# A change to a kernel

A Trainium2 kernel in raw Bass. Each change is traced through the code before it is run; then its result is given, and at the end why.

## The inputs

From the reference program:

~~~python
kernel_name = 'mk_seq_preln_d1_jaxref_r4_46033b'
_drawn_inputs = setup_inputs
def setup_inputs(seed: int=0):
    np.random.seed(seed)
    _w = jnp.asarray
    def _L0_attn_setup():
        import jax, jax.numpy as jnp
        import numpy as np
        D = 512
        H = 16
        HD = D // H
        key = jax.random.key(seed)
        k1, k2, k3 = jax.random.split(key, 3)
        x = jax.random.normal(k1, (2, 512, D), dtype=jnp.float32)
        Wqkv = jax.random.normal(k2, (D, 3 * D), dtype=jnp.float32) * D ** (-0.5)
        Wo = jax.random.normal(k3, (D, D), dtype=jnp.float32) * D ** (-0.5)
        return {'x': x, 'Wqkv': Wqkv, 'Wo': Wo}
    _L0_attn_in = _L0_attn_setup()
    def _L0_ffn_setup():
        import jax, jax.numpy as jnp
        import numpy as np
        D_MODEL = 512
        HIDDEN = int(2 * D_MODEL * 4 / 3)
        def ternary_quant(w):
            s = jnp.mean(jnp.abs(w))
            q = jnp.clip(jnp.round(w / s), -1.0, 1.0) * s
            return w + jax.lax.stop_gradient(q - w)
        key = jax.random.key(seed)
        k0, k1, k2, k3 = jax.random.split(key, 4)
        x = jax.random.normal(k0, (4, 1024, D_MODEL), dtype=jnp.float32)
        std_in = 1.0 / np.sqrt(D_MODEL)
        std_h = 1.0 / np.sqrt(HIDDEN)
        w1 = jax.random.uniform(k1, (HIDDEN, D_MODEL), jnp.float32, -std_in, std_in)
        w3 = jax.random.uniform(k2, (HIDDEN, D_MODEL), jnp.float32, -std_in, std_in)
        w2 = jax.random.uniform(k3, (D_MODEL, HIDDEN), jnp.float32, -std_h, std_h)
        return {'x': x, 'w1': w1, 'w3': w3, 'w2': w2}
    _L0_ffn_in = _L0_ffn_setup()
    _d = {'L0_attn_x': _L0_attn_in['x'], 'L0_attn_Wqkv': _L0_attn_in['Wqkv'], 'L0_attn_Wo': _L0_attn_in['Wo'], 'L0_ffn_w1': _L0_ffn_in['w1'], 'L0_ffn_w3': _L0_ffn_in['w3'], 'L0_ffn_w2': _L0_ffn_in['w2']}
    _x0 = _d['L0_attn_x']
    _d['L0_attn_x'] = jax.random.normal(jax.random.fold_in(jax.random.key(seed), 1), (4, 512, 512), dtype=_x0.dtype)
    del _x0
    return _d
def setup_inputs(seed=0):
    import zlib
    import numpy as np
    out = dict(_drawn_inputs(seed))
    spreads = {}
    factors = {}
    for name, (base, spread) in spreads.items():
        noise = np.random.default_rng([zlib.crc32(name.encode()), seed]).standard_normal(out[name].shape)
        drawn = base * np.exp(spread * noise) if base else spread * noise
        out[name] = jnp.asarray(drawn.astype(out[name].dtype))
    for name, factor in factors.items():
        out[name] = (out[name] * factor).astype(out[name].dtype)
    return out
~~~

## The kernel

This version passes the check below. Parts that the changes do not touch are left out, as marked.

~~~python
from contextlib import ExitStack
import math
import concourse.bass as bass
from concourse import mybir
F32 = mybir.dt.float32
F16 = mybir.dt.float16
ACT = mybir.ActivationFunctionType
ALU = mybir.AluOpType
AX_X = mybir.AxisListType.X
RMAX = bass.bass_isa.ReduceOp.max
RADD = bass.bass_isa.ReduceOp.add
P = 128
D = 512
S = 512
BATCHES = 4
HD = 32
HEADS = D // HD
HG = P // HD
GROUPS = HEADS // HG
KC = D // P
ST = S // P
HIDDEN = int(2 * D * 4 / 3)
HC = -(-HIDDEN // P)
HLAST = HIDDEN - (HC - 1) * P
EPS = 1e-5
NORM_SCALE = 16.0
WEIGHT_TOP = 64.0
QK_SHRINK = 1.0 / 128
V_SHRINK = 1.0 / 16
MAX_UNIT = 32768.0
MASK = 60000.0
# ... lines 32 to 41 left out
WEIGHTS = ("w1", "w3", "w2")
def order(attend, feed, prefetch, prepare):
    o = []
# ... lines 45 to 126 stand in the diff
LAST = order(False, True, False, False)
class Pass:
# ... lines 129 to 134 stand in the diff
    def slot(self, step):
        return (self.uses_before + self.uses[step]) % 2
# ... lines 137 to 144 stand in the diff
        k = self.halves_before + self.halves[step] + 1
        return k if isinstance(self.rounds, int) and self.rounds == 0 else self.rounds * MIDDLE_HALVES + k
# ... lines 147 to 152 stand in the diff
        run(Pass(MIDDLE, t, t - 1, [FIRST], t - 1))
    before = [FIRST] + [MIDDLE] * (BATCHES - 2)
    run(Pass(LAST_ATTENTION, BATCHES - 1, BATCHES - 2, before))
    run(Pass(LAST, None, BATCHES - 1, before + [LAST_ATTENTION]))
def build(nc, x, wqkv, wo, w1, w3, w2, out):
# ... lines 158 to 162 left out
    with ExitStack() as ctx:
# ... lines 164 to 167 left out
        def sem(name):
            return ctx.enter_context(nc.semaphore(name))
        wqkv_hi = sb("wqkv_hi", [P, KC, 3 * D], F16)
        wqkv_lo = sb("wqkv_lo", [P, KC, 3 * D], F16)
        wo_hi = sb("wo_hi", [P, KC, D], F16)
        wo_lo = sb("wo_lo", [P, KC, D], F16)
        t_up = {m: sb(f"{m}_ternary", [P, KC, HIDDEN], F16) for m in ("w1", "w3")}
        t_down = sb("w2_ternary", [P, HC, D], F16)
        ident = sb("ident", [P, P], F32)
        ident16 = sb("ident16", [P, P], F16)
        mask_rows = sb("mask_rows", [P, P], F16)
        mask_cols = sb("mask_cols", [P, P], F16)
        ones = sb("ones", [P, HD], F32)
        neg_half = sb("neg_half", [P, ST], F32)
        scalars = sb("scalars", [P, 32], F32)
        xn = sb("xn", [P, ST, D], F32)
        x_res = sb("x_res", [P, ST, D], F32)
        xt_hi = sb("xt_hi", [P, KC, S], F16)
        xt_lo = sb("xt_lo", [P, KC, S], F16)
        v_sb = sb("v_sb", [P, ST, D], F32)
        half_hi = sb("half_hi", [P, S], F16)
        half_lo = sb("half_lo", [P, S], F16)
        stack_of = [0, 1, 2, 0]
        q_stack = [sb(f"q_stack{i}", [P, HG, S], F16) for i in range(3)]
        k_stack = [sb(f"k_stack{i}", [P, HG, S], F16) for i in range(3)]
# ... lines 193 to 201 left out
        stats = {n: sb(f"{n}_stats", [P, ST, 6], F32) for n in "xy"}
        mean_var = {n: sb(f"{n}_mean_var", [P, ST, 2], F32) for n in "xy"}
        var_eps = {n: sb(f"{n}_var_eps", [P, ST], F32) for n in "xy"}
        rstd = {n: sb(f"{n}_rstd", [P, ST], F32) for n in "xy"}
        RAW = HC * D
# ... lines 207 to 213 left out
        yn = sb("yn", [P, ST, D], F32)
        wqkv_raw = late[:, 0:KC * 3 * D].rearrange("p (c n) -> p c n", c=KC)
        wo_raw = late[:, KC * 3 * D:KC * 4 * D].rearrange("p (c n) -> p c n", c=KC)
        raw_rows = late[:, 0:HC * D].rearrange("p (c n) -> p c n", c=HC)
        raw_down = late[:, 0:ST * HIDDEN].rearrange("p (c n) -> p c n", c=ST)
# ... lines 219 to 227 stand in the diff
        exp_scale, project_scale, down_scale, tanh_scale, tmp = 9, 10, 11, 12, 13
        abs_sum = {"w1": 14, "w3": 15, "w2": 16}
        abs_all = {"w1": 17, "w3": 18, "w2": 19}
        half_s = {"w1": 20, "w3": 21, "w2": 22}
        neg_half_s = {"w1": 23, "w3": 24, "w2": 25}
# ... lines 233 to 235 left out
        o_bank = psum("o_bank", [P, S], F32)
        sum_bank = psum("sum_bank", [P, S], F32)
        x_loaded = sem("x_loaded")
        res_loaded = [sem(f"res_loaded{i}") for i in range(ST)]
        wqkv_loaded = [sem(f"wqkv_loaded{i}") for i in range(KC)]
# ... lines 241 to 247 stand in the diff
        aggr_done = {n: sem(f"{n}_aggr_done") for n in "xy"}
        var_done = {n: sem(f"{n}_var_done") for n in "xy"}
        rstd_done = {n: sem(f"{n}_rstd_done") for n in "xy"}
        norm_done = {n: sem(f"{n}_norm_done") for n in "xy"}
        work_full = [sem(f"work_full{i}") for i in range(2)]
        work_free = [sem(f"work_free{i}") for i in range(2)]
        work_half = sem("work_half")
        score_full = sem("score_full")
        score_free = sem("score_free")
        max_ready = sem("max_ready")
# ... lines 258 to 263 stand in the diff
        o_hi_done = sem("o_hi_done")
        o_lo_done = sem("o_lo_done")
        tanh_done = sem("tanh_done")
        g_hi_done = sem("g_hi_done")
        g_lo_done = sem("g_lo_done")
        sp_passed, pool_passed, dve_passed = (sem(n) for n in ("sp_passed", "pool_passed", "dve_passed"))
        zeroed = sem("zeroed")
        consts_done = sem("consts_done")
        mask_scaled = sem("mask_scaled")
        part_max_done = sem("part_max_done")
        wmax_done = sem("wmax_done")
        reduced = sem("reduced")
        setup = sem("setup")
        weights_hi = sem("weights_hi")
        weights_split = sem("weights_split")
        pad_zeroed = sem("pad_zeroed")
        abs_summed = sem("abs_summed")
        below_done = sem("below_done")
        ternary_done = sem("ternary_done")
        turned = sem("turned")
        def count(b, per, k):
            return b * per + k
        block = ctx.enter_context(nc.Block())
        @block.sync
        def _(sp):
            def wait(semaphore, value):
                sp.wait_ge(semaphore, value)
                sp.sem_inc(sp_passed, 1)
# ... lines 292 to 294 left out
            sp.dma_start(wo_raw, wo_v).then_inc(wo_loaded, 16)
            for i in range(ST):
                sp.dma_start(x_res[:, i, :], x_v[0, :, i, :]).then_inc(res_loaded[i], 16)
            def x_load(ps):
                wait(work_full[ps.slot(("q", 0))], ps.use(("q", 0)))
# ... lines 300 to 306 stand in the diff
                use = ("max_row", g)
                wait(work_free[ps.slot(use)], ps.use(use))
                for j, src in enumerate((max_hi, max_lo)):
                    dst = q_stack[stack_of[g]][3 * HD + j:3 * HD + j + 1, :, :].rearrange("o h (t q) -> o (h t) q", q=P)
                    sp.dma_start(dst, src[:]).then_inc(max_placed[g], 16)
            def down(ps, i):
                use = ("down", i)
                wait(work_free[ps.slot(use)], ps.use(use))
                sp.dma_start(out_v[ps.ffn, :, i, :], x_res[:, i, :]).then_inc(out_stored[i], 16)
                if ps.att is not None:
                    wait(out_stored[i], count(ps.ffn, 16, 16))
                    sp.dma_start(x_res[:, i, :], x_v[ps.att, :, i, :]).then_inc(res_loaded[i], 16)
# ... lines 319 to 328 stand in the diff
                    sp.dma_start(raw_rows[:, 0:HC - 1, :],
                                 w_dram[m][0:(HC - 1) * P, :].rearrange("(c p) n -> p c n", p=P)).then_inc(raw_loaded, 16)
                    sp.dma_start(raw_rows[0:HLAST, HC - 1, :], w_dram[m][(HC - 1) * P:HIDDEN, :]).then_inc(raw_loaded, 16)
            def run(ps):
                for step in ps.steps:
# ... lines 334 to 347 left out
        def _(pool):
# ... lines 349 to 351 left out
            pool.memset(ones[:], 1.0).then_inc(consts_done, 1)
            pool.memset(neg_half[:], -0.5).then_inc(consts_done, 1)
            pool.wait_ge(zeroed, 3)
            for t in (ident, ident16):
                pool.affine_select(out=t[:], in_=t[:], compare_op=ALU.not_equal, fill=1.0, base=0,
# ... lines 357 to 371 stand in the diff
            all_reduce(womax_all, womax_all, RMAX)
            def select(ps, g, p):
                pairs = {2: 0, 4: 1}
# ... lines 375 to 396 left out
            def run(ps):
                for step in ps.steps:
                    if step[0] == "probs":
                        select(ps, step[1], step[2])
                    elif step[0] == "values":
# ... lines 402 to 421 stand in the diff
                act.activation(dst[:, :, i * P:(i + 1) * P], work[s][:].rearrange("p (c s) -> p c s", c=KC),
                               ACT.Copy).then_inc(work_half, 1)
            def qk(ps, step):
# ... lines 425 to 433 stand in the diff
                act.activation(v_sb[:, i, :], work[s][:], ACT.Copy, scale=V_SHRINK).then_inc(work_free[s], 1)
            def max_row(ps, step):
                s = ps.slot(step)
                act.wait_ge(work_full[s], ps.use(step))
                act.activation(max_hi[:], work[s][0:HG * ST, 0:P], ACT.Copy,
                               scale=1.0 / MAX_UNIT).then_inc(work_half, 1)
# ... lines 440 to 447 left out
            def gate(ps, step):
# ... lines 449 to 454 left out
                act.activation(sig[0:m, :], work[s][0:m, :], ACT.Tanh,
                               scale=scalars[0:m, tanh_scale:tanh_scale + 1]).then_inc(tanh_done, 1)
            def lin(ps, c):
                m, use = P if c < HC - 1 else HLAST, ("lin", c)
                act.wait_ge(work_free[ps.slot(use)], ps.use(use))
                act.activation(g_hi[0:m, c, :], g32[c % 2][0:m, :], ACT.Copy).then_inc(g_hi_done, 1)
# ... lines 461 to 466 stand in the diff
                act.activation(nat[:, 0:raw_n[m]], raw[m], ACT.Abs, accum_out=scalar(abs_sum[m])).then_inc(abs_summed, 1)
            def weight_turn(ps, step):
                _, m, c = step
                s, cols = ps.slot(step), P if c < HC - 1 else HLAST
                src = work[s][:, 0:256].bitcast(F16).rearrange("p (k c) -> p k c", k=KC)
                act.wait_ge(work_full[s], ps.use(step))
                if m == "w2":
                    dst = t_down[0:cols, c, :].rearrange("p (k c) -> p k c", k=KC)
                    act.activation(dst, src[0:cols, :, :], ACT.Copy).then_inc(work_free[s], 1)
                else:
# ... lines 477 to 484 stand in the diff
                    elif step[0] == "yt":
                        turned_high(ps, step, yt_hi, step[1])
# ... lines 487 to 506 left out
        def _(dve):
            steps_done = [0]
            def scalar_step(ins):
# ... lines 510 to 551 stand in the diff
                                  apply_absolute_value=True).then_inc(wmax_done, 1)
                dve.wait_ge(reduced, 2)
                scalar_step(dve.tensor_scalar(scalar(womax_all), scalar(womax_all), 1e-30, 1.0 / WEIGHT_TOP, ALU.max, ALU.mult))
                scalar_step(dve.reciprocal(scalar(wo_scale), scalar(womax_all)))
                scalar_step(dve.tensor_scalar(scalar(project_scale), scalar(womax_all), scalar(tmp),
# ... lines 557 to 566 left out
            def qk(ps, step):
                g, s = step[1], ps.slot(step)
                dst, lo_row = (q_stack, HD) if step[0] == "q" else (k_stack, 2 * HD)
                dst = dst[stack_of[g]]
                dve.wait_ge(work_half, ps.half(step))
                dve.scalar_tensor_tensor(half_lo[:], work[s][:], QK_SHRINK, half_hi[:],
                                         ALU.mult, ALU.subtract).then_inc(work_free[s], 1)
                if g == GROUPS - 1:
                    dve.wait_ge(prob_full, count(ps.att, NU * GROUPS, NU))
# ... lines 576 to 585 stand in the diff
                dve.scalar_tensor_tensor(max_lo[:], work[s][0:HG * ST, 0:P], 1.0 / MAX_UNIT, max_hi[:],
                                         ALU.mult, ALU.subtract).then_inc(work_free[s], 1)
            def maxima(ps, g, p):
                for u in (2 * p, 2 * p + 1):
                    dve.wait_ge(score_full, count(ps.att, NU * GROUPS, NU * g + u + 1))
# ... lines 591 to 597 left out
                dve.tensor_reduce(nm[:, :, :, 3], bm[:, :, 0:4:3, :], AX_X, ALU.max, negate=True).then_inc(max_ready, 1)
                dve.tensor_reduce(nm[:, :, :, 2], bm[:, :, 1:5:3, 0:3], AX_X, ALU.max, negate=True).then_inc(max_ready, 1)
                dve.tensor_reduce(nm[:, :, :, 1], bm[:, :, 2, :].rearrange("p a (h k) -> p a h k", h=2),
# ... lines 601 to 609 stand in the diff
            def project(ps, step):
                i, s = step[1], ps.slot(step)
                dve.wait_ge(work_full[s], ps.use(step))
                dve.wait_ge(res_loaded[i], count(ps.att, 16, 16))
                dve.scalar_tensor_tensor(x_res[:, i, :], work[s][:], scalar(project_scale), x_res[:, i, :],
                                         ALU.mult, ALU.add).then_inc(work_free[s], 1)
            def gate(ps, step):
# ... lines 617 to 621 left out
            def lin(ps, step):
# ... lines 623 to 629 left out
                dve.scalar_tensor_tensor(g32[c % 2][0:m, :], sig[0:m, :], G_SHRINK, work[s][0:m, :],
                                         ALU.mult, ALU.mult).then_inc(work_free[s], 1)
            def down(ps, step):
                i, s = step[1], ps.slot(step)
                dve.wait_ge(work_full[s], ps.use(step))
                dve.scalar_tensor_tensor(x_res[:, i, :], work[s][:], scalar(down_scale), x_res[:, i, :],
# ... lines 636 to 646 stand in the diff
                    scalar_step(dve.tensor_scalar(scalar(tanh_scale), scalar(half_s[m]), 1.0 / NORM_SCALE, None, ALU.mult))
                if m == "w2":
                    k = 8.0 / (2.0 * NORM_SCALE ** 2 * G_SHRINK)
# ... lines 650 to 669 stand in the diff
                        turned_low(ps, step, yt_hi, yt_lo, step[1])
                    elif step[0] in ("q", "k"):
                        qk(ps, step)
                    elif step[0] == "max_row":
                        max_row(ps, step)
                    elif step[0] == "scores":
                        maxima(ps, step[1], step[2])
                    elif step[0] == "values":
# ... lines 678 to 694 stand in the diff
                        lin(ps, step)
                    elif step[0] == "down":
                        down(ps, step)
# ... lines 698 to 704 stand in the diff
            pe.wait_ge(consts_done, 8)
            def open_work(ps, step):
                s, k = ps.slot(step), ps.use(step) - 1
                if not (isinstance(k, int) and k == 0):
                    pe.wait_ge(work_free[s], k)
                return s
            def evacuated(ps, step):
                pe.wait_ge(work_free[ps.slot(step)], ps.use(step))
# ... lines 713 to 716 left out
            def turn(ps, step, src, ready, b):
                i = step[1]
                s = open_work(ps, step)
                pe.wait_ge(ready, count(b, ST, i + 1))
                for c in range(KC):
                    last = pe.transpose(work[s][:, c * P:(c + 1) * P], src[:, i, c * P:(c + 1) * P], ident[:])
                last.then_inc(work_full[s], 1)
            def split_terms(a_hi, a_lo, b_hi, b_lo):
                return [(a_hi, b_hi), (a_hi, b_lo), (a_lo, b_hi)]
            def qk(ps, step):
# ... lines 727 to 734 stand in the diff
                        pe.wait_ge(weights_split, c + 1)
                    for n, (w, xx) in enumerate(split_terms(wqkv_hi, wqkv_lo, xt_hi, xt_lo)):
                        last = pe.matmul(work[s][:], w[:, c, cols], xx[:, c, :],
                                         start=(c == 0 and n == 0), stop=(c == KC - 1 and n == 2))
                last.then_inc(work_full[s], 1)
# ... lines 740 to 770 left out
            def probs_(ps, g, p):
# ... lines 772 to 775 left out
                for u in (2 * p, 2 * p + 1):
# ... lines 777 to 779 left out
                    for h, tile, off, n in UNITS[u]:
                        kt = ST - 1 - tile
                        last = pe.matmul(bank[:, off:off + n], k[0:rows, h, kt * P:(kt + 1) * P],
                                         q[0:rows, h, S - n:S], start=True, stop=True)
                    last.then_inc(prob_full, 1)
            def values(ps, g):
                if g == 0:
                    evacuated(ps, ("v", ST - 2))
                    evacuated(ps, ("v", ST - 1))
# ... lines 789 to 804 stand in the diff
                if i == 0:
                    pe.wait_ge(o_lo_done, count(ps.att, GROUPS, GROUPS))
                    if ps.first:
                        pe.wait_ge(weights_split, KC + 1)
# ... lines 809 to 833 left out
            def weight_turn(ps, step):
                _, m, c = step
# ... lines 836 to 843 stand in the diff
                        last = pe.transpose(bank[0:cols, k * P:(k + 1) * P], src, ident16[:])
                    else:
                        src = nat[:, c * D + k * P:c * D + (k + 1) * P]
                        last = pe.transpose(bank[:, k * P:(k + 1) * P], src, ident16[:])
                last.then_inc(work_full[s], 1)
# ... lines 849 to 855 stand in the diff
                        qk(ps, step)
                    elif step[0] == "v":
# ... lines 858 to 876 left out
def kernel(**inputs):
# ... lines 878 to 882 left out
    for name in _INS:
        a = np.ascontiguousarray(inputs[name])
        arrays[f"in_{name}"] = a
        args.append(nc.dram_tensor(f"in_{name}", a.shape, mybir.dt.from_np(a.dtype), kind="ExternalInput").ap())
# ... lines 887 to 890 left out
~~~

## The check

Each version is built for the chip and then run in the instruction-level simulator with its race detector on. The run must end, and the outputs must be finite and agree with the reference within bounds. A version can fail by a data race, a semaphore race, a deadlock, NaN or inf, wrong values, a read of memory that it has not written, or a refusal by the build. The simulator fills memory that was never written with NaN and refuses most reads of bytes that still belong to an earlier tile.

## Change 1, to the kernel above

~~~diff
--- before.py
+++ after.py
@@ -45,82 +45,86 @@
     fillers = []
     if feed:
         for c in range(HC):
-            fillers += [("gate", c), ("lin", c)]
+            fillers += [[("gate", c)], [("lin", c)]]
     if prepare:
-        fillers += [("weight_load", "w1"), None, ("weight_sum", "w1"), None]
         for m, after in zip(WEIGHTS, WEIGHTS[1:] + (None,)):
-            fillers += [("weight_ternary", m), None]
+            fillers.append([("weight_ternary", m, 0)])
+            for c in range(1, HC):
+                fillers.append([("weight_ternary", m, c), ("weight_turn", m, c - 1)])
             if after:
-                fillers.append(("weight_load", after))
-            fillers += [("weight_turn", m, c) for c in range(HC)]
+                fillers.append([("weight_load", after)])
+            fillers.append([("weight_turn", m, HC - 1)])
             if after:
-                fillers += [("weight_sum", after), None]
+                fillers += [[]] * 4 + [[("weight_sum", after)]] + [[]] * 4
     rate = 2 if prepare else 1
     def fill(k):
         for _ in range(k * rate):
             if fillers:
-                step = fillers.pop(0)
-                if step:
-                    o.append(step)
+                o.extend(fillers.pop(0))
     if not attend:
-        o += [("norm_y",)] + [("yt", i) for i in range(ST)]
+        o += [("stats_y", i) for i in range(ST)]
+        for i in range(ST):
+            o += [("norm_y", i), ("yt", i)]
         fill(len(fillers))
         return o + [("down", i) for i in range(ST)]
-    o += [("xt", i) for i in range(ST)]
-    if feed:
-        o.append(("norm_y",))
     if prepare:
-        o += [("q", 0), ("k", 0)]
-    o += [("v", i) for i in range(ST)]
-    if not prepare:
-        o += [("q", 0), ("k", 0)]
+        o += [("xt", i) for i in range(ST)]
+        o.append(("weight_split",))
+    o += [("q", 0), ("k", 0)]
     if prefetch:
         o.append(("x_load",))
     if prepare:
-        o.append(("wo_split",))
+        o += [("weight_load", WEIGHTS[0]), ("wo_split",)]
     if feed:
-        o += [("yt", i) for i in range(ST)]
-    fill(4)
+        o += [("stats_y", i) for i in range(ST)] + [("norm_y", i) for i in range(ST)]
+    o += [("v", i) for i in range(ST)]
+    after_piece = [[], [("q", 1)], [], [("k", 1)], []]
+    if feed:
+        after_piece = [[("yt", 0)], [("q", 1)], [("yt", 1), ("yt", 2)], [("k", 1)], [("yt", 3)]]
     for p in range(PIECES):
         o.append(("scores", 0, p))
-        if p == 1:
-            o.append(("q", 1))
-        elif p == 3:
-            o.append(("k", 1))
-        else:
-            fill(1)
+        o += after_piece[p]
+    if prepare:
+        o.append(("weight_sum", WEIGHTS[0]))
     fill(1)
     o.append(("max_row", 0))
-    fill(3)
+    fill(2)
     for g in range(GROUPS - 1):
         for p in range(PIECES):
             o += [("scores", g + 1, p), ("probs", g, p)]
             if p in (1, 3) and g + 2 < GROUPS:
                 o.append(("q" if p == 1 else "k", g + 2))
-            elif p == 3 or (p == 1 and g + 2 == GROUPS):
+            else:
                 fill(1)
-        fill(1)
+            if g == GROUPS - 2 and prefetch and p < ST:
+                o.append(("stats_x", p))
         o += [("max_row", g + 1), ("values", g)]
-        if g == 1 and prefetch:
-            o.append(("norm_x",))
-        fill(2)
     for p in range(PIECES):
         o.append(("probs", GROUPS - 1, p))
-        if p < 3:
-            fill(1)
+        if prefetch and p < ST:
+            o.append(("norm_x", p))
+        fill(1)
     fill(len(fillers))
     if feed:
         o += [("down", 0), ("down", 1)]
     o.append(("values", GROUPS - 1))
     if feed:
         o += [("down", 2), ("down", 3)]
-    o += [("project", i) for i in range(ST)]
+    if prefetch:
+        o += [("xt_next", 0), ("xt_next", 1)]
+    for i in range(ST):
+        o.append(("project", i))
+        if prefetch and i < 2:
+            o.append(("xt_next", 2 + i))
     return o
-HALF_STEPS = ("xt", "yt", "q", "k", "max_row")
-WORK_STEPS = ("xt", "yt", "q", "k", "v", "max_row", "project", "gate", "lin", "down", "weight_turn")
+HALF_STEPS = ("xt", "xt_next", "yt", "q", "k", "max_row")
+WORK_STEPS = ("xt", "xt_next", "yt", "q", "k", "v", "max_row", "project", "gate", "lin", "down", "weight_turn")
 def numbered(steps, kinds):
     found = [s for s in steps if s[0] in kinds]
     return {s: n for n, s in enumerate(found)}
+def from_end(steps, step):
+    uses = numbered(steps, WORK_STEPS)
+    return len(uses) - uses[step]
 FIRST = order(True, False, True, True)
 MIDDLE = order(True, True, True, False)
 LAST_ATTENTION = order(True, True, False, False)
@@ -129,6 +133,7 @@
     def __init__(self, steps, att, ffn, before=(), rounds=0):
         self.steps, self.att, self.ffn, self.rounds = steps, att, ffn, rounds
         self.first = steps is FIRST
+        self.steps_before = before[-1] if before else None
         self.uses, self.halves = numbered(steps, WORK_STEPS), numbered(steps, HALF_STEPS)
         self.uses_before = sum(len(numbered(s, WORK_STEPS)) for s in before)
         self.halves_before = sum(len(numbered(s, HALF_STEPS)) for s in before)
@@ -137,8 +142,8 @@
     def use(self, step):
         k = (self.uses_before + self.uses[step]) // 2 + 1
         return k if isinstance(self.rounds, int) and self.rounds == 0 else self.rounds * (MIDDLE_USES // 2) + k
-    def project_before(self, i):
-        n = self.uses_before - ST + i
+    def previous(self, step):
+        n = self.uses_before - from_end(self.steps_before, step)
         k = n // 2 + 1
         return n % 2, k if isinstance(self.rounds, int) and self.rounds == 0 else self.rounds * (MIDDLE_USES // 2) + k
     def half(self, step):
@@ -147,6 +152,8 @@
 MIDDLE_USES = len(numbered(MIDDLE, WORK_STEPS))
 MIDDLE_HALVES = len(numbered(MIDDLE, HALF_STEPS))
 assert MIDDLE_USES % 2 == 0
+for s in [("project", i) for i in range(ST)] + [("xt_next", i) for i in range(ST)]:
+    assert from_end(FIRST, s) == from_end(MIDDLE, s)
 def passes(engine, run):
     run(Pass(FIRST, 0, None))
     with engine.Fori(1, BATCHES - 1) as t:
@@ -219,9 +226,7 @@
         raw = {"w1": late[:, 0:HC * D], "w3": late[:, 0:HC * D], "w2": late[:, 0:ST * HIDDEN]}
         raw_n = {"w1": HC * D, "w3": HC * D, "w2": ST * HIDDEN}
         nat = late[:, HC * D:HC * D + HC * D // 2].bitcast(F16)
-        below = yn[:].rearrange("p i d -> p (i d)").bitcast(F16)
-        BELOW = 2 * ST * D
-        TERNARY_PARTS = -(-RAW // BELOW)
+        below = yn[:].rearrange("p i d -> p (i d)").bitcast(F16)[:, 0:2 * D].rearrange("p (r d) -> p r d", r=2)
         def scalar(i, n=1):
             return scalars[:, i:i + n]
         wmax_part, wmax_all, w_scale, wo_part, womax_all, wo_scale = 0, 4, 5, 6, 7, 8
@@ -241,7 +246,8 @@
         wo_loaded = sem("wo_loaded")
         raw_loaded = sem("raw_loaded")
         out_stored = [sem(f"out_stored{i}") for i in range(ST)]
-        placed = sem("placed")
+        hi_placed = sem("hi_placed")
+        lo_placed = sem("lo_placed")
         stacked = [sem(f"stacked{g}") for g in range(GROUPS)]
         max_placed = [sem(f"max_placed{g}") for g in range(GROUPS)]
         stats_done = {n: sem(f"{n}_stats_done") for n in "xy"}
@@ -258,6 +264,7 @@
         prob_full = sem("prob_full")
         prob_free = sem("prob_free")
         selected = sem("selected")
+        sums_full = sem("sums_full")
         values_full = sem("values_full")
         inv_done = sem("inv_done")
         o_ready = sem("o_ready")
@@ -300,7 +307,8 @@
                 sp.dma_start(xn[:], x_v[ps.att + 1]).then_inc(x_loaded, 16)
             def stack(ps, g):
                 i = stack_of[g]
-                wait(placed, count(ps.att, 2 * GROUPS, 2 * g + 2))
+                wait(hi_placed, count(ps.att, 2 * GROUPS, 2 * g + 2))
+                wait(lo_placed, count(ps.att, 2 * GROUPS, 2 * g + 2))
                 sp.dma_start(q_stack[i][2 * HD:3 * HD, :, :], q_stack[i][0:HD, :, :]).then_inc(stacked[g], 16)
                 sp.dma_start(k_stack[i][HD:2 * HD, :, :], k_stack[i][0:HD, :, :]).then_inc(stacked[g], 16)
             def max_row(ps, g):
@@ -319,10 +327,10 @@
             def weight_load(m):
                 n = WEIGHTS.index(m)
                 if n == 0:
-                    sp.wait_ge(weights_split, KC + 1)
+                    sp.wait_ge(weights_split, KC)
                     sp.wait_ge(pad_zeroed, 1)
                 else:
-                    sp.wait_ge(ternary_done, TERNARY_PARTS * n)
+                    sp.wait_ge(ternary_done, HC * n)
                 if m == "w2":
                     sp.dma_start(raw_down, w2.rearrange("(c p) n -> p c n", p=P)).then_inc(raw_loaded, 16)
                 else:
@@ -357,15 +365,15 @@
                                    pattern=[[-1, P]], channel_multiplier=1).then_inc(consts_done, 1)
             pool.affine_select(out=mask_cols[:], in_=mask_cols[:], compare_op=ALU.is_ge, fill=MASK, base=0,
                                pattern=[[-1, P]], channel_multiplier=1).then_inc(consts_done, 1)
-            def power(n, b):
-                for i in range(ST):
-                    pool.wait_ge(var_done[n], count(b, ST, i + 1))
-                    pool.tensor_tensor(rstd[n][:, i:i + 1], var_eps[n][:, i:i + 1], neg_half[:, 0:1],
-                                       ALU.pow).then_inc(rstd_done[n], 1)
+            def power(n, b, i):
+                pool.wait_ge(var_done[n], count(b, ST, i + 1))
+                pool.tensor_tensor(rstd[n][:, i:i + 1], var_eps[n][:, i:i + 1], neg_half[:, 0:1],
+                                   ALU.pow).then_inc(rstd_done[n], 1)
             def all_reduce(dst, src, op):
                 pool.partition_all_reduce(scalar(dst), scalar(src), P, op).then_inc(reduced, 1)
             pool.wait_ge(consts_done, 8)
-            power("x", 0)
+            for i in range(ST):
+                power("x", 0, i)
             pool.wait_ge(wmax_done, 1)
             all_reduce(wmax_all, wmax_all, RMAX)
             pool.wait_ge(wmax_done, 2)
@@ -402,20 +410,21 @@
                         values(ps, step[1])
                     elif step[0] == "lin":
                         lin(ps, step[1])
-                    elif step[0] == "norm_x":
-                        power("x", ps.att + 1)
-                    elif step[0] == "norm_y":
-                        power("y", ps.ffn)
+                    elif step[0] == "stats_x":
+                        power("x", ps.att + 1, step[1])
+                    elif step[0] == "stats_y":
+                        power("y", ps.ffn, step[1])
                     elif step[0] == "weight_sum":
                         weight_sum(step[1])
             passes(pool, run)
         @block.scalar
         def _(act):
-            for c in range(KC):
-                if c == 0:
-                    act.wait_ge(setup, 2)
-                act.activation(wqkv_hi[:, c, :], wqkv_raw[:, c, :], ACT.Copy,
-                               scale=scalar(w_scale)).then_inc(weights_hi, 1)
+            def weight_split():
+                for c in range(KC):
+                    if c == 0:
+                        act.wait_ge(setup, 2)
+                    act.activation(wqkv_hi[:, c, :], wqkv_raw[:, c, :], ACT.Copy,
+                                   scale=scalar(w_scale)).then_inc(weights_hi, 1)
             def turned_high(ps, step, dst, i):
                 s = ps.slot(step)
                 act.wait_ge(work_full[s], ps.use(step))
@@ -425,9 +434,15 @@
                 g = step[1]
                 s, n = ps.slot(step), 2 * g + (step[0] == "k")
                 if n or not ps.first:
-                    act.wait_ge(placed, count(ps.att, 2 * GROUPS, n))
+                    act.wait_ge(hi_placed, count(ps.att, 2 * GROUPS, n))
+                    act.wait_ge(lo_placed, count(ps.att, 2 * GROUPS, n))
                 act.wait_ge(work_full[s], ps.use(step))
                 act.activation(half_hi[:], work[s][:], ACT.Copy, scale=QK_SHRINK).then_inc(work_half, 1)
+                act.wait_ge(work_half, ps.half(step))
+                dst = (q_stack if step[0] == "q" else k_stack)[stack_of[g]]
+                for h in range(HG):
+                    last = act.activation(dst[0:HD, h, :], half_hi[HD * h:HD * (h + 1), :], ACT.Copy)
+                last.then_inc(hi_placed, 1)
             def v(ps, step):
                 i, s = step[1], ps.slot(step)
                 act.wait_ge(work_full[s], ps.use(step))
@@ -461,6 +476,8 @@
             def weight_sum(ps, m):
                 n = WEIGHTS.index(m)
                 act.wait_ge(raw_loaded, (32, 64, 80)[n])
+                if n == 0:
+                    act.wait_ge(weights_split, KC + 1)
                 if n:
                     last = ("weight_turn", WEIGHTS[n - 1], HC - 1)
                     act.wait_ge(work_full[ps.slot(last)], ps.use(last))
@@ -477,8 +494,10 @@
                     act.activation(t_up[m][:, :, c * P:c * P + cols], src[:, :, 0:cols], ACT.Copy).then_inc(work_free[s], 1)
             def run(ps):
                 for step in ps.steps:
-                    if step[0] == "xt":
+                    if step[0] in ("xt", "xt_next"):
                         turned_high(ps, step, xt_hi, step[1])
+                    elif step[0] == "weight_split":
+                        weight_split()
                     elif step[0] == "wo_split":
                         act.wait_ge(setup, 5)
                         act.activation(wo_hi[:], wo_raw, ACT.Copy, scale=scalar(wo_scale)).then_inc(weights_hi, 1)
@@ -510,42 +529,44 @@
                 steps_done[0] += 1
                 ins.then_inc(setup, 1)
                 dve.wait_ge(setup, steps_done[0])
-            def norm(n, b, src, dst, ready):
-                for i in range(ST):
-                    ready(i)
-                    dve.bn_stats(stats[n][:, i, :], src[:, i, :]).then_inc(stats_done[n], 1)
-                    dve.wait_ge(stats_done[n], count(b, ST, i + 1))
-                    dve.sem_inc(dve_passed, 1)
-                    dve.bn_aggr(mean_var[n][:, i, :], stats[n][:, i, :]).then_inc(aggr_done[n], 1)
-                    dve.wait_ge(aggr_done[n], count(b, ST, i + 1))
-                    dve.tensor_scalar(var_eps[n][:, i:i + 1], mean_var[n][:, i, 1:2], EPS, NORM_SCALE ** -2,
-                                      ALU.add, ALU.mult).then_inc(var_done[n], 1)
-                for i in range(ST):
-                    dve.wait_ge(rstd_done[n], count(b, ST, i + 1))
-                    dve.tensor_scalar(dst[:, i, :], src[:, i, :], mean_var[n][:, i, 0:1], rstd[n][:, i:i + 1],
-                                      ALU.subtract, ALU.mult).then_inc(norm_done[n], 1)
+            def statistics(n, b, src, i):
+                dve.bn_stats(stats[n][:, i, :], src[:, i, :]).then_inc(stats_done[n], 1)
+                dve.wait_ge(stats_done[n], count(b, ST, i + 1))
+                dve.sem_inc(dve_passed, 1)
+                dve.bn_aggr(mean_var[n][:, i, :], stats[n][:, i, :]).then_inc(aggr_done[n], 1)
+                dve.wait_ge(aggr_done[n], count(b, ST, i + 1))
+                dve.tensor_scalar(var_eps[n][:, i:i + 1], mean_var[n][:, i, 1:2], EPS, NORM_SCALE ** -2,
+                                  ALU.add, ALU.mult).then_inc(var_done[n], 1)
+            def norm(n, b, src, dst, i):
+                dve.wait_ge(rstd_done[n], count(b, ST, i + 1))
+                dve.tensor_scalar(dst[:, i, :], src[:, i, :], mean_var[n][:, i, 0:1], rstd[n][:, i:i + 1],
+                                  ALU.subtract, ALU.mult).then_inc(norm_done[n], 1)
             for i in range(3):
                 dve.memset(k_stack[i][3 * HD:P, :, :], MAX_UNIT).then_inc(consts_done, 1)
-            norm("x", 0, xn, xn, lambda i: dve.wait_ge(x_loaded, 16) if i == 0 else None)
-            for c in range(KC):
+            dve.wait_ge(x_loaded, 16)
+            for i in range(ST):
+                statistics("x", 0, xn, i)
+            for i in range(ST):
+                norm("x", 0, xn, xn, i)
+            def part_max(c):
                 dve.wait_ge(wqkv_loaded[c], 16)
-                last = dve.tensor_reduce(scalar(wmax_part + c), wqkv_raw[:, c, :], AX_X, ALU.max,
-                                         apply_absolute_value=True)
-                last.then_inc(part_max_done, 1)
-            dve.wait_ge(part_max_done, KC)
-            dve.tensor_reduce(scalar(wmax_all), scalar(wmax_part, KC), AX_X, ALU.max).then_inc(wmax_done, 1)
-            dve.wait_ge(reduced, 1)
-            scalar_step(dve.tensor_scalar(scalar(tmp), scalar(wmax_all), 1e-30, 1.0 / WEIGHT_TOP, ALU.max, ALU.mult))
-            scalar_step(dve.reciprocal(scalar(w_scale), scalar(tmp)))
-            for c in range(KC):
-                dve.wait_ge(weights_hi, c + 1)
-                dve.scalar_tensor_tensor(wqkv_lo[:, c, :], wqkv_raw[:, c, :], scalar(w_scale), wqkv_hi[:, c, :],
-                                         ALU.mult, ALU.subtract).then_inc(weights_split, 1)
-            shrink = NORM_SCALE * QK_SHRINK
-            scalar_step(dve.tensor_scalar(scalar(exp_scale), scalar(tmp), scalar(tmp), HD ** -0.5 / shrink ** 2,
-                                          ALU.mult, ALU.mult))
-            dve.wait_ge(consts_done, 8)
-            dve.tensor_scalar(mask_rows[:], ident[:], -MASK, None, ALU.mult).then_inc(mask_scaled, 1)
+                dve.tensor_reduce(scalar(wmax_part + c), wqkv_raw[:, c, :], AX_X, ALU.max,
+                                  apply_absolute_value=True).then_inc(part_max_done, 1)
+            def weight_split():
+                dve.wait_ge(part_max_done, KC)
+                dve.tensor_reduce(scalar(wmax_all), scalar(wmax_part, KC), AX_X, ALU.max).then_inc(wmax_done, 1)
+                dve.wait_ge(reduced, 1)
+                scalar_step(dve.tensor_scalar(scalar(tmp), scalar(wmax_all), 1e-30, 1.0 / WEIGHT_TOP, ALU.max, ALU.mult))
+                scalar_step(dve.reciprocal(scalar(w_scale), scalar(tmp)))
+                shrink = NORM_SCALE * QK_SHRINK
+                scalar_step(dve.tensor_scalar(scalar(exp_scale), scalar(tmp), scalar(tmp), HD ** -0.5 / shrink ** 2,
+                                              ALU.mult, ALU.mult))
+                dve.wait_ge(consts_done, 8)
+                dve.tensor_scalar(mask_rows[:], ident[:], -MASK, None, ALU.mult).then_inc(mask_scaled, 1)
+                for c in range(KC):
+                    dve.wait_ge(weights_hi, c + 1)
+                    dve.scalar_tensor_tensor(wqkv_lo[:, c, :], wqkv_raw[:, c, :], scalar(w_scale), wqkv_hi[:, c, :],
+                                             ALU.mult, ALU.subtract).then_inc(weights_split, 1)
             def wo_split():
                 dve.wait_ge(wo_loaded, 16)
                 dve.tensor_reduce(scalar(womax_all), wo_raw.rearrange("p c n -> p (c n)"), AX_X, ALU.max,
@@ -576,10 +597,9 @@
                 elif not ps.first:
                     dve.wait_ge(prob_full, count(ps.att, NU * GROUPS, 0))
                 dve.wait_ge(work_free[s], ps.use(step))
-                for src, row in ((half_hi, 0), (half_lo, lo_row)):
-                    for h in range(HG):
-                        last = dve.tensor_copy(dst[row:row + HD, h, :], src[HD * h:HD * (h + 1), :])
-                last.then_inc(placed, 1)
+                for h in range(HG):
+                    last = dve.tensor_copy(dst[lo_row:lo_row + HD, h, :], half_lo[HD * h:HD * (h + 1), :])
+                last.then_inc(lo_placed, 1)
             def max_row(ps, step):
                 s = ps.slot(step)
                 dve.wait_ge(work_half, ps.half(step))
@@ -601,9 +621,10 @@
                                   AX_X, ALU.max, negate=True).then_inc(max_ready, 1)
                 dve.tensor_scalar(nm[:, :, :, 0], bm[:, :, 1:5:3, 3], -1.0, None, ALU.mult).then_inc(max_ready, 1)
             def values(ps, g):
-                dve.wait_ge(values_full, count(ps.att, GROUPS, g + 1))
+                dve.wait_ge(sums_full, count(ps.att, GROUPS, g + 1))
                 dve.reciprocal(inv_sum[:], sum_bank[:]).then_inc(inv_done, 1)
                 dve.wait_ge(inv_done, count(ps.att, GROUPS, g + 1))
+                dve.wait_ge(values_full, count(ps.att, GROUPS, g + 1))
                 if g or not ps.first:
                     dve.wait_ge(o_lo_done, count(ps.att, GROUPS, g))
                 dve.tensor_tensor(o_sb[:], o_bank[:], inv_sum[:], ALU.mult).then_inc(o_ready, 1)
@@ -636,11 +657,10 @@
                                          ALU.mult, ALU.add).then_inc(work_free[s], 1)
             def weight_load(m):
                 if m == "w1":
-                    dve.wait_ge(weights_split, KC + 1)
+                    dve.wait_ge(weights_split, KC)
                     dve.memset(raw_rows[:, HC - 1, :], 0.0).then_inc(pad_zeroed, 1)
-            def weight_ternary(m):
-                n, size = WEIGHTS.index(m), raw_n[m]
-                dve.wait_ge(reduced, 3 + n)
+            def weight_scales(m):
+                dve.wait_ge(reduced, 3 + WEIGHTS.index(m))
                 scalar_step(dve.tensor_scalar(scalar(half_s[m]), scalar(abs_all[m]), 0.5 / (HIDDEN * D), None, ALU.mult))
                 scalar_step(dve.tensor_scalar(scalar(neg_half_s[m]), scalar(half_s[m]), -1.0, None, ALU.mult))
                 if m == "w1":
@@ -650,20 +670,32 @@
                     scalar_step(dve.tensor_scalar(scalar(down_scale), scalar(half_s["w1"]), scalar(half_s["w3"]), k,
                                                   ALU.mult, ALU.mult))
                     scalar_step(dve.tensor_scalar(scalar(down_scale), scalar(down_scale), scalar(half_s[m]), None, ALU.mult))
-                for part in range(TERNARY_PARTS):
-                    a, z = part * BELOW, min(size, (part + 1) * BELOW)
-                    done = TERNARY_PARTS * n + part
-                    if done:
-                        dve.wait_ge(ternary_done, done)
-                    dve.tensor_scalar(below[:, 0:z - a], raw[m][:, a:z], scalar(neg_half_s[m]), None,
-                                      ALU.is_lt).then_inc(below_done, 1)
-                    dve.wait_ge(below_done, done + 1)
-                    dve.scalar_tensor_tensor(nat[:, a:z], raw[m][:, a:z], scalar(half_s[m]), below[:, 0:z - a],
-                                             ALU.is_gt, ALU.subtract).then_inc(ternary_done, 1)
+            def weight_ternary(m, c):
+                if c == 0:
+                    weight_scales(m)
+                done = HC * WEIGHTS.index(m) + c
+                cols = P if c < HC - 1 else HLAST
+                if m == "w2":
+                    src, dst = (t.rearrange("p (k n) -> p k n", k=ST)[:, :, c * P:c * P + cols]
+                                for t in (raw[m], nat[:, 0:ST * HIDDEN]))
+                    under = below[:, done % 2, 0:ST * cols].rearrange("p (k n) -> p k n", k=ST)
+                else:
+                    src, dst = raw[m][:, c * D:(c + 1) * D], nat[:, c * D:(c + 1) * D]
+                    under = below[:, done % 2, :]
+                if done >= 2:
+                    dve.wait_ge(ternary_done, done - 1)
+                dve.tensor_scalar(under, src, scalar(neg_half_s[m]), None, ALU.is_lt).then_inc(below_done, 1)
+                dve.wait_ge(below_done, done + 1)
+                dve.scalar_tensor_tensor(dst, src, scalar(half_s[m]), under,
+                                         ALU.is_gt, ALU.subtract).then_inc(ternary_done, 1)
             def run(ps):
                 for step in ps.steps:
-                    if step[0] == "xt":
+                    if step[0] in ("xt", "xt_next"):
                         turned_low(ps, step, xt_hi, xt_lo, step[1])
+                        if step[0] == "xt":
+                            part_max(step[1])
+                    elif step[0] == "weight_split":
+                        weight_split()
                     elif step[0] == "wo_split":
                         wo_split()
                     elif step[0] == "yt":
@@ -678,17 +710,19 @@
                         values(ps, step[1])
                     elif step[0] == "project":
                         project(ps, step)
+                    elif step[0] == "stats_x":
+                        if step[1] == 0:
+                            dve.wait_ge(x_loaded, count(ps.att + 1, 16, 16))
+                        statistics("x", ps.att + 1, xn, step[1])
                     elif step[0] == "norm_x":
-                        b = ps.att + 1
-                        def loaded(i):
-                            if i == 0:
-                                dve.wait_ge(x_loaded, count(b, 16, 16))
-                        norm("x", b, xn, xn, loaded)
+                        norm("x", ps.att + 1, xn, xn, step[1])
+                    elif step[0] == "stats_y":
+                        bank, value = ps.previous(("project", step[1]))
+                        dve.wait_ge(work_free[bank], value)
+                        dve.sem_inc(dve_passed, 1)
+                        statistics("y", ps.ffn, x_res, step[1])
                     elif step[0] == "norm_y":
-                        def projected(i):
-                            bank, value = ps.project_before(i)
-                            dve.wait_ge(work_free[bank], value)
-                        norm("y", ps.ffn, x_res, yn, projected)
+                        norm("y", ps.ffn, x_res, yn, step[1])
                     elif step[0] == "gate":
                         gate(ps, step)
                     elif step[0] == "lin":
@@ -698,7 +732,7 @@
                     elif step[0] == "weight_load":
                         weight_load(step[1])
                     elif step[0] == "weight_ternary":
-                        weight_ternary(step[1])
+                        weight_ternary(step[1], step[2])
             passes(dve, run)
         @block.tensor
         def _(pe):
@@ -727,8 +761,12 @@
                 g = step[1]
                 s = open_work(ps, step)
                 if step == ("q", 0):
-                    evacuated(ps, ("xt", ST - 1))
-                    evacuated(ps, ("xt", ST - 2))
+                    for i in (ST - 2, ST - 1):
+                        if ps.first:
+                            evacuated(ps, ("xt", i))
+                        else:
+                            bank, value = ps.previous(("xt_next", i))
+                            pe.wait_ge(work_free[bank], value)
                 cols = slice((step[0] == "k") * D + g * P, (step[0] == "k") * D + (g + 1) * P)
                 for c in range(KC):
                     if ps.first and step == ("q", 0):
@@ -789,16 +827,16 @@
                 pe.wait_ge(selected, count(ps.att, SELECTS * GROUPS, SELECTS * (g + 1)))
                 if g or not ps.first:
                     pe.wait_ge(o_ready, count(ps.att, GROUPS, g))
-                for kt in range(ST):
-                    for bank, ones_side in ((o_bank, False), (sum_bank, True)):
+                for bank, full in ((sum_bank, sums_full), (o_bank, values_full)):
+                    for kt in range(ST):
                         for h in range(HG):
                             u, off, n = [(u, off, n) for u in range(NU) for hh, tile, off, n in UNITS[u]
                                          if (hh, tile) == (h, ST - 1 - kt)][0]
                             col = (g * HG + h) * HD
-                            lhs = ones[:] if ones_side else v_sb[:, kt, col:col + HD]
+                            lhs = ones[:] if bank is sum_bank else v_sb[:, kt, col:col + HD]
                             last = pe.matmul(bank[HD * h:HD * (h + 1), S - n:S], lhs, probs[:, u, off:off + n],
                                              start=(kt == 0), stop=(kt == ST - 1), skip_group_check=True)
-                last.then_inc(values_full, 1)
+                    last.then_inc(full, 1)
             def project(ps, step):
                 i = step[1]
                 s = open_work(ps, step)
@@ -836,8 +874,7 @@
                 s = open_work(ps, step)
                 cols = P if c < HC - 1 else HLAST
                 bank = work[s][:, 0:256].bitcast(F16)
-                if c == 0:
-                    pe.wait_ge(ternary_done, TERNARY_PARTS * (WEIGHTS.index(m) + 1))
+                pe.wait_ge(ternary_done, HC * WEIGHTS.index(m) + c + 1)
                 for k in range(KC):
                     if m == "w2":
                         src = nat[:, 0:ST * HIDDEN].rearrange("p (k n) -> p k n", k=ST)[:, k, c * P:c * P + cols]
@@ -849,7 +886,9 @@
             def run(ps):
                 for step in ps.steps:
                     if step[0] == "xt":
-                        turn(ps, step, xn, norm_done["x"], ps.att)
+                        turn(ps, step, xn, norm_done["x"], 0)
+                    elif step[0] == "xt_next":
+                        turn(ps, step, xn, norm_done["x"], ps.att + 1)
                     elif step[0] == "yt":
                         turn(ps, step, yn, norm_done["y"], ps.ffn)
                     elif step[0] in ("q", "k"):
~~~

### Trace

1. Hunks in order.
- `order`: fillers become lists; ternary steps carry a chunk; `xt` only in FIRST; `xt_next`, `stats_x/y`, `norm_x/y` per row tile; `weight_load` w1 ahead of `wo_split`.
- `from_end`, `previous`: bank and value of `work_free` for the preceding pass.
- `below`: two 512-wide F16 halves in `yn`.
- `placed` becomes `hi_placed`, `lo_placed`; new `sums_full`.
- SP: `stack` waits on both; `weight_load` waits KC, then HC*n.
- Pool: `power` per tile.
- ACT: weight split as a step; high halves copied into the stacks; `weight_sum` w1 waits KC+1.
- DVE: statistics split from norm; weight split a step; low copies only; reciprocal after `sums_full`; chunked ternary.
- PE: `q0` waits on `xt_next`; sum and output banks filled in turn; per-chunk wait in `weight_turn`; `xt_next` turns.

2. Numbering. HIDDEN = 1365, HC = 11, HLAST = 85. Work uses in FIRST: 4 xt + 4 xt_next + 8 q/k + 4 v + 4 max_row + 4 project + 33 turns = 61. MIDDLE: 4+4 (yt)+8+4+4+4+11+11+4 = 54, so the parity assert holds and each round adds 27. Both passes end `xt_next 0,1, project 0, xt_next 2, project 1, xt_next 3, project 2,3`, giving distances from the end 8,7,6,5,4,3,2,1; the new assert holds. `n = self.uses_before - from_end(...)` for project 3 entering MIDDLE is 60: bank 0, value 31, equal to its own `use`. LAST takes LAST_ATTENTION, whose projects are 4..1 from the end. Halves likewise include `xt_next` in both count and round size.

3. `after_piece` has five entries. Are there five pieces? Four heads of 128+256+384+512 columns make 5120, ten banks; with two units a piece and `pairs = {2: 0, 4: 1}` this gives five. No index overrun.

4. Can `q0` of MIDDLE read `xt` too early? It waits for `xt_next` 2 and 3, at distances 5 and 3: the same bank. That also covers `xt_next` 1 at 7. The other bank holds `xt_next` 0 at 8; `open_work` for `q0` waits for distance 2 in that bank. All four are evacuated. `v` now follows `q0`. The PE body of `v` is left out; the printed order gives it evacuated data.

5. Overwriting `xt_hi/lo` in the tail: the ACT write waits `work_full` of an `xt_next` transpose that PE runs after all q, k, v of the pass. The Trainium skill's TensorE page states that matmuls start and complete in program order, so the readers are done. The same argument covers `x_load` over `xn`: the previous pass's `xt_next`, or FIRST's `xt`, precede `q0`, whose `work_full` SP awaits.

6. `yt` is no longer consecutive. Uses: yt0 n, q1 n+1, yt1 n+2, yt2 n+3, k1 n+4, yt3 n+5, gate 0 n+6. Suspicion: waits on the last two `yt` now cover one bank only. The gate's PE lines are left out, but `open_work` for gate 0 awaits k1 at n+4, which covers yt0 and yt1; yt3's value covers yt2. All yt precede gate 0 because the first filler is taken after the five pieces. The n+5 wait itself sits among unseen unchanged lines, which had to wait for yt3 before as well.

7. ACT now writes stack rows 0..31, and the `prob_full` wait stays on DVE. For g = 3, `stack_of` returns buffer 0, still group 0's. Does anything order ACT after group 0's probs? `q3` is placed in the g = 1 loop at p = 1, after all `("probs", 0, p)`. ACT's `act.wait_ge(work_full[s], ps.use(step))` comes before the copy, and PE completes in order. Group 0's stacking DMA read the rows before PE's scores. For the next pass's g = 0, `q0` follows probs 3. This closes without the DVE wait.

8. `half_hi` reuse: ACT waits `hi_placed` and `lo_placed` at n. `lo_placed` follows DVE's `work_free` wait, so the subtraction that reads `half_hi` is complete. ACT reads its own `half_hi` only after `act.wait_ge(work_half, ps.half(step))`. `half_lo` is next written after a later `work_half`, hence after `lo_placed`. SP stacks after both counts 2g+2, so PE, which consumes stacked rows, is behind the low rows too. Each copy is 32 partitions from 32h to 0, both quadrant starts, F16 SBUF; the Trainium skill's SBUF page states dim 0 alone gives partitions, and these slices respect it.

9. `late`, in fp32 columns: `wqkv_raw` 0..6144, `wo_raw` 6144..8192, `raw_rows` 0..5632, `nat` 5632..8448. Loading w1 after `weights_split >= KC` touches only `wqkv_raw`; ACT's reads precede through `weights_hi`, and `pad_zeroed` orders the memset with the DMA. `nat` overlaps `wo_raw`; its first write is the Abs output of `weight_sum`, which now waits KC+1. That is the needed replacement. Pad rows 85..127 stay zero for w3.

10. Ternary. w1 chunk 0: done 0, half 0, no wait. Chunk 1: half 1. Chunk 2: waits `ternary_done >= 1`, the reader of half 0. Chunk 10: waits 9. w2's last: done 32, 4 × 85 = 340 elements. w2 middle: 4 × 128 = 512, exactly a half. `below_done` values done+1 match. PE needs HC*index + c + 1, and turn c reads exactly the columns chunk c wrote. w3's load waits 11, so raw is free. `weight_sum` for w3 waits on `work_full` of w1's turn 10 before overwriting `nat`; DVE's w3 writes wait on `reduced` 4, behind that sum. `yn` carries real data only from MIDDLE.

11. Setup counts: tmp 1, w_scale 2, exp_scale 3, then wo 4 and 5. ACT waits 2 and 5: unchanged meaning. Pool's preamble needs `wmax_done` 2, from `wo_split`; the DVE steps before it (xt, weight_split, q0, k0, weight_load) need from Pool only `reduced` 1, the initial rstd and its part of `consts_done` 8. No cycle. `consts_done` 8 does not depend on the moved block.

12. Statistics: pool runs `power` at the `stats` steps, in the same list order as DVE, and norms wait `rstd_done`. `stats_x` waits 16*(att+2): one initial load plus att+1 later ones. `xn` is overwritten in place only after rstd, itself after its statistics. `stats_y` waits the project evacuations and precedes `down`.

13. `values`: PE completes `sum_bank`, increments `sums_full`, then fills `o_bank`. DVE's reciprocal reads a different bank from the one PE writes, so no collision per the Trainium skill's PSUM page. The product waits `values_full`; the next group waits `o_ready`, which follows both reads. Each quadrant of each bank still starts at kt = 0 with n = 512.

14. Other waits: SP blocked on w3's load waits only for earlier listed steps; every new dependency points to an earlier or the same step, so no deadlock is seen. The net gain is two semaphores.

15. No fault survives. The riskiest new access is ACT's high-half write into `q_stack[0]` for group 3 without a `prob_full` wait; `act.wait_ge(work_full[s], ps.use(step))` orders it behind group 0's probs. The remaining doubt lies in the unseen PE bodies of `v` and `gate`. The forecast is a pass.

Verdict before the run: it passes the check (chance of passing: 86 in 100).

### Result

The version passed the check.

## Why change 1 passed

A near version failed with a data race:

~~~text
RaceCondition: Single-core race (core 0)
WRITE(half_hi) without proper synchronization with prior op READ(half_hi) which is Activation instruction #10, but this WRITE is only synchronized with Activation instructions through #9.
Prior Instruction I-727 : ACT Activation wait:S[work_half]>=5 out=[dt.float16@q_stack0_set:[[2048, 32], [1, 512]]] in=[dt.float16@half_hi_set:[[512, 32], [1, 512]], 0, 1, 0] func=ActivationFunctionType.Copy 
Current Instruction I-733 : ACT Activation wait:S[work_full1]>=3 out=[dt.float16@half_hi_set:[[512, 128], [1, 512]]] in=[dt.float32@work1_set:[[512, 128], [1, 512]], 0, 0.0078125, 0] func=ActivationFunctionType.Copy  update:S[work_half]++1
~~~

From that version to this one:

~~~diff
--- before.py
+++ after.py
@@ -435,4 +435,5 @@
                 s, n = ps.slot(step), 2 * g + (step[0] == "k")
                 if n or not ps.first:
+                    act.wait_ge(hi_placed, count(ps.att, 2 * GROUPS, n))
                     act.wait_ge(lo_placed, count(ps.att, 2 * GROUPS, n))
                 act.wait_ge(work_full[s], ps.use(step))
~~~

The change makes ACT both writer and reader of `half_hi`: after writing it, ACT copies four 32-row slices into the stack. The next q or k step rewrites `half_hi` on the same engine.

The line that keeps this right is `act.wait_ge(hi_placed, count(ps.att, 2 * GROUPS, n))`, because `last.then_inc(hi_placed, 1)` hangs on the final copy.

The near version lacks only that wait. Its message names both sides. I-727 waits `work_half>=5`, which is four `xt` halves plus q0, and reads 32 rows of `half_hi` into `q_stack0`: q0's copy of head 0, the first after that wait. I-733 waits `work_full1>=3`, k0's value (use 5, bank 1), and writes `half_hi`.

`lo_placed` alone orders I-733 behind DVE, which waited only for the `half_hi` write. Likely that write is #9, the limit the message gives. ACT's own later copies, from #10, are not covered.

Before the change DVE made the high and low copies and one `placed` count covered both. The deciding rule, that queue order alone does not order this pair, comes from the message. The Trainium skill calls ACT's queue strict FIFO; this overlap was not run on the chip.

The trace in hindsight. The forecast was right. Step 8 decided it, quoting both waits at n, but it credits only the `lo_placed` side, "the subtraction that reads `half_hi` is complete", and never says what the `hi_placed` wait is for: the four ACT copies that read `half_hi`. Step 15 ranked the group 3 stack write riskiest; that ordering also holds. The recounted numbers stand: 61 and 54 uses, value 31, `nat` from 5632 to 8448, 33 ternary chunks.

Step 6 leaned on left-out `gate` lines ("which had to wait for yt3 before as well"), step 4 on the left-out PE `v` body, and steps 3 and 13 on `PIECES` and `UNITS`, which are not printed. The pass settles those doubts for the simulator only.

To carry over. When a copy out of a reused staging buffer moves to the engine that also refills that buffer, check that the refill waits on that copy's own completion, and not just on the other engine's copy or on program order.
